# Retiming of the TensorE schedule in the graph stage: context lag and placement of the maxima pieces within a round

A Trainium2 kernel in raw Bass, reviewed for correctness before it was run.

## The reference

~~~python
import numpy as np
import jax
import jax.numpy as jnp
def _softmax(x, axis=-1):
    return jax.nn.softmax(x, axis=axis)
def _gelu(x):
    return jax.nn.gelu(x, approximate=True)
def _silu(x):
    return jax.nn.silu(x)
def _sigmoid(x):
    return jax.nn.sigmoid(x)
def _layernorm(x, axis=-1, eps=1e-05):
    m = jnp.mean(x, axis=axis, keepdims=True)
    v = jnp.var(x, axis=axis, keepdims=True)
    return (x - m) / jnp.sqrt(v + eps)
def _scatter_add(tgt, idx, src, axis=0):
    return tgt.at[idx].add(src)
def _segment_sum(src, seg, n):
    return jax.ops.segment_sum(src, seg, n)
kernel_name = 'mk_seq_preln_d1_jaxref_r8_59ac3a'
def setup_inputs(seed: int=0):
    np.random.seed(seed)
    _w = jnp.asarray
    def _L0_attn_setup():
        import jax, jax.numpy as jnp
        import numpy as np
        DIM = 128
        HEADS = 8
        DIM_QK = 64
        MAX_POS = 10
        SCALE = DIM_QK ** (-0.5)
        key = jax.random.key(seed)
        ks = jax.random.split(key, 6)
        b, n = (4, 256)
        x = jax.random.normal(ks[0], (b, n, DIM), dtype=jnp.float32)
        mask = jnp.ones((b, n), dtype=bool)
        s = DIM ** (-0.5)
        W_qk = jax.random.normal(ks[1], (DIM, DIM_QK * HEADS * 2), dtype=jnp.float32) * s
        W_v = jax.random.normal(ks[2], (DIM, DIM), dtype=jnp.float32) * s
        W_out = jax.random.normal(ks[3], (DIM, DIM), dtype=jnp.float32) * s
        b_out = jnp.zeros((DIM,), dtype=jnp.float32)
        conv = jax.random.normal(ks[4], (HEADS, 2 * MAX_POS + 1), dtype=jnp.float32) * 0.02
        return {'x': x, 'mask': mask, 'W_qk': W_qk, 'W_v': W_v, 'W_out': W_out, 'b_out': b_out, 'conv': conv}
    _L0_attn_in = _L0_attn_setup()
    def _L0_ffn_setup():
        import jax, jax.numpy as jnp
        import numpy as np
        NUM_NOD = 6
        MAX_PREV = 5
        NUM_EDGE = 20
        D = 128
        H = 8
        LN_EPS = 1e-06
        def _layernorm(x, g, b):
            mu = jnp.mean(x, axis=-1, keepdims=True)
            var = jnp.mean(jnp.square(x - mu), axis=-1, keepdims=True)
            return (x - mu) * jax.lax.rsqrt(var + LN_EPS) * g + b
        def _mha(q, k, v, wq, wk, wv, wo):
            B, S, d = q.shape
            dh = d // H
            qh = (q @ wq).reshape(B, S, H, dh)
            kh = (k @ wk).reshape(B, S, H, dh)
            vh = (v @ wv).reshape(B, S, H, dh)
            scores = jnp.einsum('bqhd,bkhd->bhqk', qh, kh) / jnp.sqrt(jnp.asarray(dh, q.dtype))
            attn = jax.nn.softmax(scores, axis=-1)
            ctx = jnp.einsum('bhqk,bkhd->bqhd', attn, vh).reshape(B, S, d)
            return ctx @ wo
        key = jax.random.key(seed)
        ks = jax.random.split(key, 12)
        B, S = (8, 128)
        scale = 1.0 / np.sqrt(D)
        return {'inputs': jax.random.normal(ks[0], (B, S, D), jnp.float32), 'ew': jax.random.uniform(ks[1], (NUM_NOD, 3), jnp.float32), 'act_w': jax.random.uniform(ks[2], (NUM_NOD,), jnp.float32), 'We': jax.random.normal(ks[3], (NUM_EDGE, D, D), jnp.float32) * scale, 'be': jnp.zeros((NUM_EDGE, D), jnp.float32), 'Wq': jax.random.normal(ks[4], (NUM_NOD, D, D), jnp.float32) * scale, 'Wk': jax.random.normal(ks[5], (NUM_NOD, D, D), jnp.float32) * scale, 'Wv': jax.random.normal(ks[6], (NUM_NOD, D, D), jnp.float32) * scale, 'Wo': jax.random.normal(ks[7], (NUM_NOD, D, D), jnp.float32) * scale, 'ln_g': jnp.ones((D,), jnp.float32), 'ln_b': jnp.zeros((D,), jnp.float32)}
    _L0_ffn_in = _L0_ffn_setup()
    _d = {'L0_attn_x': _L0_attn_in['x'], 'L0_attn_mask': _L0_attn_in['mask'], 'L0_attn_W_qk': _L0_attn_in['W_qk'], 'L0_attn_W_v': _L0_attn_in['W_v'], 'L0_attn_W_out': _L0_attn_in['W_out'], 'L0_attn_b_out': _L0_attn_in['b_out'], 'L0_attn_conv': _L0_attn_in['conv'], 'L0_ffn_ew': _L0_ffn_in['ew'], 'L0_ffn_act_w': _L0_ffn_in['act_w'], 'L0_ffn_We': _L0_ffn_in['We'], 'L0_ffn_be': _L0_ffn_in['be'], 'L0_ffn_Wq': _L0_ffn_in['Wq'], 'L0_ffn_Wk': _L0_ffn_in['Wk'], 'L0_ffn_Wv': _L0_ffn_in['Wv'], 'L0_ffn_Wo': _L0_ffn_in['Wo'], 'L0_ffn_ln_g': _L0_ffn_in['ln_g'], 'L0_ffn_ln_b': _L0_ffn_in['ln_b']}
    _x0 = _d['L0_attn_x']
    _d['L0_attn_x'] = jax.random.normal(jax.random.fold_in(jax.random.key(seed), 1), (4, 1024, 128), dtype=_x0.dtype)
    del _x0
    return _d
def reference(L0_attn_x, L0_attn_mask, L0_attn_W_qk, L0_attn_W_v, L0_attn_W_out, L0_attn_b_out, L0_attn_conv, L0_ffn_ew, L0_ffn_act_w, L0_ffn_We, L0_ffn_be, L0_ffn_Wq, L0_ffn_Wk, L0_ffn_Wv, L0_ffn_Wo, L0_ffn_ln_g, L0_ffn_ln_b):
    def _L0_attn_ref(x, mask, W_qk, W_v, W_out, b_out, conv):
        import jax, jax.numpy as jnp
        import numpy as np
        DIM = 128
        HEADS = 8
        DIM_QK = 64
        MAX_POS = 10
        SCALE = DIM_QK ** (-0.5)
        b, n, _ = x.shape
        h, dqk = (HEADS, DIM_QK)
        dv = DIM // h
        qk = x @ W_qk
        q, k = jnp.split(qk, 2, axis=-1)
        v = x @ W_v
        q = q.reshape(b, n, h, dqk).transpose(0, 2, 1, 3)
        k = k.reshape(b, n, h, dqk).transpose(0, 2, 1, 3)
        v = v.reshape(b, n, h, dv).transpose(0, 2, 1, 3)
        dots = jnp.einsum('bhid,bhjd->bhij', q, k) * SCALE
        seq = jnp.arange(n)
        dist = jnp.clip(seq[None, :] - seq[:, None], -MAX_POS, MAX_POS) + MAX_POS
        bias = conv[:, dist]
        attn = jax.nn.softmax(dots + bias[None], axis=-1)
        out = jnp.einsum('bhij,bhjd->bhid', attn, v)
        out = out.transpose(0, 2, 1, 3).reshape(b, n, h * dv)
        return out @ W_out + b_out
    def _L0_ffn_ref(inputs, ew, act_w, We, be, Wq, Wk, Wv, Wo, ln_g, ln_b):
        import jax, jax.numpy as jnp
        import numpy as np
        NUM_NOD = 6
        MAX_PREV = 5
        NUM_EDGE = 20
        D = 128
        H = 8
        LN_EPS = 1e-06
        def _layernorm(x, g, b):
            mu = jnp.mean(x, axis=-1, keepdims=True)
            var = jnp.mean(jnp.square(x - mu), axis=-1, keepdims=True)
            return (x - mu) * jax.lax.rsqrt(var + LN_EPS) * g + b
        def _mha(q, k, v, wq, wk, wv, wo):
            B, S, d = q.shape
            dh = d // H
            qh = (q @ wq).reshape(B, S, H, dh)
            kh = (k @ wk).reshape(B, S, H, dh)
            vh = (v @ wv).reshape(B, S, H, dh)
            scores = jnp.einsum('bqhd,bkhd->bhqk', qh, kh) / jnp.sqrt(jnp.asarray(dh, q.dtype))
            attn = jax.nn.softmax(scores, axis=-1)
            ctx = jnp.einsum('bhqk,bkhd->bqhd', attn, vh).reshape(B, S, d)
            return ctx @ wo
        nodes = {-1: inputs}
        lind = 0
        for c in range(NUM_NOD):
            nsrc = min(c + 1, MAX_PREV)
            snode = c - nsrc
            eq, ek, ev = (lind + nsrc - 1, lind, lind + nsrc // 2)
            in_q, in_k, in_v = (c - 1, snode, snode + nsrc // 2)
            q = ew[c, 0] * (nodes[in_q] @ We[eq] + be[eq])
            k = ew[c, 1] * (nodes[in_k] @ We[ek] + be[ek])
            v = ew[c, 2] * (nodes[in_v] @ We[ev] + be[ev])
            o = _mha(q, k, v, Wq[c], Wk[c], Wv[c], Wo[c])
            nodes[c] = act_w[c] * o + q
            lind += nsrc
        out = nodes[NUM_NOD - 1]
        return _layernorm(out, ln_g, ln_b)
    x = L0_attn_x
    x = x + _L0_attn_ref(_layernorm(x, axis=-1), L0_attn_mask, L0_attn_W_qk, L0_attn_W_v, L0_attn_W_out, L0_attn_b_out, L0_attn_conv)
    x = x + _L0_ffn_ref(_layernorm(x, axis=-1), L0_ffn_ew, L0_ffn_act_w, L0_ffn_We, L0_ffn_be, L0_ffn_Wq, L0_ffn_Wk, L0_ffn_Wv, L0_ffn_Wo, L0_ffn_ln_g, L0_ffn_ln_b)
    return x
_drawn_inputs = setup_inputs
def setup_inputs(seed=0):
    import zlib
    import numpy as np
    out = dict(_drawn_inputs(seed))
    spreads = {'L0_attn_b_out': (0.0, 0.1),
     'L0_ffn_be': (0.0, 0.1),
     'L0_ffn_ln_g': (1.0, 0.2),
     'L0_ffn_ln_b': (0.0, 0.1)}
    factors = {'L0_attn_conv': 64.0, 'L0_ffn_Wq': 64.0, 'L0_ffn_Wk': 64.0}
    for name, (base, spread) in spreads.items():
        noise = np.random.default_rng([zlib.crc32(name.encode()), seed]).standard_normal(out[name].shape)
        drawn = base * np.exp(spread * noise) if base else spread * noise
        out[name] = jnp.asarray(drawn.astype(out[name].dtype))
    for name, factor in factors.items():
        out[name] = (out[name] * factor).astype(out[name].dtype)
    return out
~~~

## The kernel before

This version passed the check below.

Parts that the change does not touch are left out, as marked.

~~~python
from contextlib import ExitStack
import numpy as np
import concourse.bass as bass
from concourse import mybir
F32 = mybir.dt.float32
F32R = mybir.dt.float32r
BF16 = mybir.dt.bfloat16
ACT = mybir.ActivationFunctionType
ALU = mybir.AluOpType
AX = mybir.AxisListType
P = 128
BATCH, TOK, DIM = 4, 1024, 128
HEADS, QUAD, DV = 8, 4, 16
SLOT = 32
CHUNK = 512
NCHUNK = TOK // CHUNK
KB = TOK // P
BPC = CHUNK // P
DQK = 64
MAXPOS = 10
NREL = 2 * MAXPOS + 1
SCALE_A = DQK ** -0.5
KROWS_A = 96
MROW_A = DQK
WIN = 2 * P + MAXPOS
EPS_X = 1e-5
EPS_G = 1e-6
NE = 512
HALF_STEPS = NCHUNK * KB
PIECES = QUAD * KB
ENTRIES = 3 * QUAD
BLOCKS = 2 * PIECES
NODES = 6
UNITS = NODES * BATCH
SCALE_B = DV ** -0.5
TERMS = ((0, 0), (0, 1), (1, 0))
MROW_B = DV * len(TERMS)
KROWS_B = MROW_B + 2
UNIT_STEPS = 2 * HALF_STEPS
WP_COLS = 2 * P + 2
WF_COLS = 2 * P + 1
# ... lines 42 to 67 left out
def program(nc, x, w_qk, w_v, w_out, b_out, conv, conv_rev, ew, act_w, We, be, Wq, Wk, Wv, Wo, ln_g, ln_b,
            ident, exchange, out):
    def dram(name, shape):
        return nc.dram_tensor(name, shape, F32, kind="Internal").ap()
# ... lines 72 to 82 left out
    with ExitStack() as ctx:
        def psum(name, n):
            return ctx.enter_context(nc.psum_tensor(name, [P, n], F32))
# ... lines 86 to 90 left out
        sid = ctx.enter_context(nc.sbuf_tensor("ident_sb", [P, P], F32))
        stored = ctx.enter_context(nc.semaphore("node_stored"))
        with nc.sbuf_tensor("tab_scores", [P, 2, HEADS, WIN], F32) as tabS, \
                nc.sbuf_tensor("tab_maxima", [P, 2, HEADS, WIN], F32R) as tabM:
# ... lines 95 to 100 left out
def allocators(nc, ctx):
    def sb(name, shape, dt=F32):
        return ctx.enter_context(nc.sbuf_tensor(name, shape, dt))
    def sem(name):
        return ctx.enter_context(nc.semaphore(name))
    return sb, sem
def prelude(nc, psM, psS, psX, sid, exchange, x_rows, conv, conv_rev, ew, act_w, We, be, Wq, Wk, Wv, Wo, ident,
            xnt, ext, wpd, wvd, wfd, tabS, tabM):
    EDGES, EDGE = edges(), We.shape[0]
# ... lines 110 to 338 left out
def first_attention(nc, psM, psS, psO, psX, sid, x_rows, w_qk, w_v, w_out, b_out, conv, xnt, x1d, node, tabS, tabM,
                    stored):
    with ExitStack() as ctx:
# ... lines 342 to 387 left out
        PJ = 8
        PJ_ORDER = [(qk, j, c) for j in range(2) for qk in range(2) for c in range(NCHUNK)]
        TWICE_STEP = {2: 0, 3: 1, 5: 4, 6: 5}
        Q_PJ = [n for n in range(PJ) if not PJ_ORDER[n][0]]
        V_STEP, MT_STEP, FIRST_M, M_STEPS = 4, 15, 4, 11
        FO = {0: 5, 1: 11}
        FT = {0: 8, 1: 14}
        def pieces_at(s):
            first, last = (min(max(0, n), M_STEPS) for n in (s - FIRST_M, s - FIRST_M + 1))
            return range(PIECES * first // M_STEPS, PIECES * last // M_STEPS)
        def pj_bank(n):
            return psM[n % 4 // 2][:, CHUNK * (n % 2):CHUNK * (n % 2) + CHUNK]
        with nc.Block() as block:
            @block.sync
            def _(sp):
# ... lines 403 to 409 left out
                for q in range(2):
                    for i in range(QUAD):
                        h = QUAD * q + i
                        sp.dma_start(wo[SLOT * i + DV * q:SLOT * i + DV * q + DV], w_out[h * DV:(h + 1) * DV, :]).then_inc(w_in, D16)
                def maxima(hh, q):
                    sp.wait_ge(mt_copied, hh + 1)
                    for k in range(2):
# ... lines 417 to 433 left out
                def batch(b, first, last):
# ... lines 435 to 441 left out
                    load_rows(b, 0)
                    maxima(2 * b + 1, 1)
                    x1_store(b, 0)
                    node_store(b, 0)
                    load_rows(b, 1)
                    if not last:
                        maxima(2 * b + 2, 0)
                sp.wait_ge(padded, 1)
                maxima(0, 0)
                batch(0, True, False)
                with sp.Fori(1, BATCH - 1) as b:
# ... lines 453 to 459 left out
            def _(pe):
# ... lines 461 to 471 left out
                def values(hh, q):
# ... lines 473 to 475 left out
                    ins.then_inc(v_ready, 1)
                def maxima(hh, q, p):
                    i, qb = p // KB, p % KB
                    if p < 2:
# ... lines 480 to 540 left out
                def half(hh, b, q, first, last):
                    for s in range(HALF_STEPS):
                        scores(hh, q, s, 0, last)
                        scores(hh, q, s, 1, last)
                        if not last:
                            for p in pieces_at(s)[:2]:
                                maxima(hh + 1, 1 - q, p)
                            if s < PJ // 2:
                                project(hh + 1, 1 - q, 2 * s)
# ... lines 550 to 575 left out
                        if not last:
                            for p in pieces_at(s)[2:]:
                                maxima(hh + 1, 1 - q, p)
                pe.wait_ge(w_in, (3 + 2 * QUAD) * D16)
                pe.wait_ge(consts, 1)
# ... lines 581 to 583 left out
                for p in range(PIECES):
                    maxima(0, 0, p)
                pe.wait_ge(v_copied, 1)
                turn_maxima(0)
# ... lines 588 to 676 left out
            def _(dve):
                def low(hh, q, n):
# ... lines 679 to 686 left out
                    ins.then_inc(pj_low, 1)
                def maxima(hh, p):
                    dve.wait_ge(mx_ready, PIECES * hh + p + 1)
                    if p == 0 and not (isinstance(hh, int) and hh == 0):
# ... lines 691 to 738 left out
                def half(hh, b, q, first, last):
                    begin = first and q == 0
                    for s in range(HALF_STEPS):
                        if not last:
                            for p in pieces_at(s)[:2]:
                                maxima(hh + 1, p)
                            if s < PJ // 2:
                                low(hh + 1, 1 - q, 2 * s)
# ... lines 747 to 760 left out
                        if not last:
                            for p in pieces_at(s)[2:]:
                                maxima(hh + 1, p)
                            if s == MT_STEP - 1:
                                maxima_final(hh + 1, 1 - q)
# ... lines 766 to 777 left out
                for p in range(PIECES):
                    maxima(0, p)
                maxima_final(0, 0)
                turned_maxima(0)
# ... lines 782 to 793 left out
                rows_norm(BATCH - 1, 1)
            @block.gpsimd
            def _(pool):
                def normalise(hh, q, c):
                    g = NCHUNK * hh + c
                    pool.wait_ge(rec_ready, g + 1)
                    if not (isinstance(hh, int) and hh < 2):
                        pool.wait_ge(fo_ready, hh - q - NCHUNK + c + 1)
                    if not q:
                        nc.gpsimd.tensor_tensor(cn[:, 0, c], c32[:, c], rec[:], ALU.mult).then_inc(cn_done, 1)
                        return
                    nc.gpsimd.tensor_tensor(cn[:, 1, c], c32[:, c], rec[:], ALU.mult).then_inc(cn_alone, 1)
                    pool.wait_ge(cn_alone, hh + c)
                    nc.gpsimd.tensor_tensor(cn[:, 1, c], cn[:, 1, c], cn[:, 0, c], ALU.add).then_inc(cn_done, 1)
                def again(hh, q, kb):
                    start = isinstance(hh, int) and hh == 0
                    if start and kb == 0:
                        pool.wait_ge(pj_high, PJ)
                    if not start:
                        used = known(pool, QUAD * (HALF_STEPS * (hh - 1) + KB + kb + 1))
                        pool.wait_ge(consts, 1)
                        pool.wait_ge(s_ready, used)
                    cols = slice(P * kb, P * kb + P)
                    nc.gpsimd.tensor_scalar(khm[0:DQK, :, cols], khl[q][0:DQK, :, cols].bitcast(F32), 0.0, None, ALU.add
                                            ).then_inc(k_again, 1)
                def half(hh, q, first, last):
                    if not (first and q == 0):
                        normalise(hh - 1, 1 - q, 1)
                    if not last:
                        for kb in range(2):
                            again(hh + 1, 1 - q, kb)
                    normalise(hh, q, 0)
                    if not last:
                        for kb in range(2, KB):
                            again(hh + 1, 1 - q, kb)
                for q in range(2):
                    nc.gpsimd.memset(qlm[q][DQK:KROWS_A].bitcast(F32), 0.0)
                nc.gpsimd.memset(khm[DQK:KROWS_A].bitcast(F32), 0.0).then_inc(padded, 1)
                pool.wait_ge(padded, 1)
                nc.gpsimd.memset(khm[MROW_A:MROW_A + 2].bitcast(F32), -1.0).then_inc(padded, 1)
                for kb in range(KB):
                    again(0, 0, kb)
                half(0, 0, True, False)
                half(1, 1, True, False)
                with pool.Fori(1, BATCH - 1) as b:
                    half(2 * b, 0, False, False)
                    half(2 * b + 1, 1, False, False)
                half(2 * BATCH - 2, 0, False, False)
                half(2 * BATCH - 1, 1, False, True)
                normalise(2 * BATCH - 1, 1, 1)
def known(eng, value):
    return value if isinstance(value, int) else eng.snap(eng.to_reg(value))
def one(i):
    return slice(i, i + 1) if isinstance(i, int) else bass.ds(i, 1)
def graph(nc, psM, psP, psO, psX, sid, wpd, wvd, wfd, node, partd, invd, stored):
    with ExitStack() as ctx:
        sb, sem = allocators(nc, ctx)
        qs = [sb(f"qs{i}", [P, QUAD, TOK], F32R) for i in range(2)]
        ks = [sb(f"ks{i}", [P, QUAD, TOK], F32R) for i in range(2)]
        vs = [sb(f"vs{i}", [P, KB, HEADS, SLOT]) for i in range(2)]
        pt = sb("pt_b", [P, ENTRIES, CHUNK])
        part = sb("part", [P, 2, 2, TOK], F32R)
        full = sb("full", [P, 2, TOK])
        neg = sb("neg", [QUAD, TOK])
        xq, xk, xv, xf = sb("xq", [P, TOK]), sb("xk", [P, TOK]), sb("xv", [P, TOK]), sb("xf", [P, TOK])
        wp, wv, wf = sb("wp", [P, WP_COLS]), sb("wv_b", [P, P]), sb("wf", [P, WF_COLS])
        mx2 = sb("mx2_b", [P, 2 * BLOCKS])
        mx = sb("mx_b", [P, 2 * PIECES])
        m32 = sb("m32_b", [PIECES, P])
        mpart = sb("mpart", [PIECES, 2, P], F32R)
        c32 = sb("c32_b", [P, 2, CHUNK])
        rec = [sb(f"rec_b{q}", [P, CHUNK]) for q in range(2)]
        den, inv = sb("den_b", [P, CHUNK // SLOT]), sb("inv_b", [P, CHUNK // SLOT])
        dent = sb("dent_b", [P, CHUNK])
        wide = [sb(f"wide_b{q}", [P, CHUNK // SLOT, SLOT]) for q in range(2)]
        cn = sb("cn_b", [P, 2, NCHUNK, CHUNK])
        nt = sb("nt_b", [P, NCHUNK, CHUNK])
        ones = sem("b_ones")
        minus, minus_in = sem("b_minus"), sem("b_minus_in")
        p_in, v_in, f_in = sem("b_p_in"), sem("b_v_in"), sem("b_f_in")
        pj_ready, pj_copied, split_done = sem("b_pj_ready"), sem("b_pj_copied"), sem("b_split_done")
        spilled = sem("b_spilled")
        stacked = [sem("b_stacked0"), sem("b_stacked1")]
        v_ready, v_copied = sem("b_v_ready"), sem("b_v_copied")
        mx_ready, mx_done, mx_final = sem("b_mx_ready"), sem("b_mx_done"), sem("b_mx_final")
        mt_ready, mt_copied, mp_done = sem("b_mt_ready"), sem("b_mt_copied"), sem("b_mp_done")
        mrow = [sem("b_mrow0"), sem("b_mrow1")]
        s_ready, exp_done, pv_done = sem("b_s_ready"), sem("b_exp_done"), sem("b_pv_done")
        cn_alone = sem("b_cn_alone")
        o_copied, cn_done = sem("b_o_copied"), sem("b_cn_done")
        den_in, inverted, inv_out, rec_in = sem("b_den_in"), sem("b_inverted"), sem("b_inv_out"), sem("b_rec_in")
        den_step, rec_ready = sem("b_den_step"), sem("b_rec_ready")
        fin_ready, fin_copied = sem("b_fin_ready"), sem("b_fin_copied")
        PJ = 2 * NCHUNK
        NS = QUAD * UNIT_STEPS
        NG = 2 * NCHUNK
        STACK = 4 * len(TERMS) * D16
        MROWS = 4 * D16
        REC = QUAD * D16
        LAST = UNITS - 1
        LAG = (6, 10)
        PLAN = {2: ("turn", 0, 1), 8: ("output", -1, 0), 11: ("project", 2, 0), 14: ("project", 2, 1), 17: ("project", 2, 2),
                20: ("project", 2, 3), 24: ("output", -1, 1), 30: ("values", 1, 0), 34: ("values", 1, 1), 50: ("turn", 1, 0)}
        FIRST_PLAN = {**PLAN, 28: ("turn", 0, 1)}
        del FIRST_PLAN[2]
        LAST_PLAN = {**PLAN, 63: ("output", 0, 0)}
        def rounds_of(u):
            plan = FIRST_PLAN if u == 0 else LAST_PLAN if u == LAST else PLAN
            out, n = [], 0
            while n < NS:
                kind, ahead, k = plan.get(len(out), ("score", 0, n))
                if not 0 <= u + ahead <= LAST:
                    kind, ahead, k = "score", 0, n
                out.append((kind, u + ahead, k))
                if kind == "score":
                    n += 2
            return out
        ROUND = [rounds_of(u) for u in range(UNITS)]
        BASE = [sum(len(ROUND[w]) for w in range(u)) for u in range(UNITS + 1)]
        SIZES = []
        for q in range(2):
            while sum(SIZES) < BLOCKS * (q + 1):
                SIZES.append(min(2 - len(SIZES) % 2, BLOCKS * (q + 1) - sum(SIZES)))
        NM = len(SIZES)
        HALF_M = NM // 2
        AHEAD = HALF_M + 4
        def exps(u, n):
            return NS // 2 * u + (n + 1) // 2
        def filled(u, r):
            return NS * u + 2 * sum(kind == "score" for kind, _, _ in ROUND[u][:r])
        def steps_at(u, r):
            since = filled(u, r) - (LAG[u == LAST] if r else LAG[0])
            until = filled(u, r + 1) - LAG[u == LAST]
            return range(max(0, since // QUAD), until // QUAD)
        GROUP_ROUND = {BASE[u] + r: (S + 1) // KB - 1 for u in range(UNITS) for r in range(len(ROUND[u]))
                       for S in steps_at(u, r) if S % KB == KB - 1}
        def pieces_at(u, r, half):
            if u == LAST:
                return []
            todo = ([(0, p) for p in range(AHEAD, NM)] if u == 0 else []) + [(u + 1, p) for p in range(NM)]
            k, n = 2 * r + half, 2 * len(ROUND[u])
            return todo[len(todo) * k // n:len(todo) * (k + 1) // n]
        def bank(u, r):
            return (psM[0], psM[1], psP)[r % 3] if u == LAST else psM[r % 2]
        with nc.Block() as block:
            @block.sync
            def _(sp):
                def row(t, i):
                    return t[one(i)].rearrange("o p n -> (o p) n")
                def load_projection(w):
                    c, query_at = w // BATCH, w
                    key_at = w % BATCH + w // (5 * BATCH) * BATCH
                    if w:
                        sp.wait_ge(pj_copied, PJ * w)
                    sp.wait_ge(stored, NCHUNK * D16 * (w + 1))
                    sp.dma_start(wp[:], row(wpd, c)).then_inc(p_in, D16)
                    sp.dma_start(xq[:], row(node, query_at)).then_inc(p_in, D16)
                    sp.dma_start(xk[:], row(node, key_at)).then_inc(p_in, D16)
                def load_values(w):
                    c, value_at = w // BATCH, (w // BATCH + 1) // 2 * BATCH + w % BATCH
                    if w:
                        sp.wait_ge(v_ready, 2 * w)
                    sp.wait_ge(stored, NCHUNK * D16 * (w + 1))
                    sp.dma_start(wv[:], row(wvd, c)).then_inc(v_in, D16)
                    sp.dma_start(xv[:], row(node, value_at)).then_inc(v_in, D16)
                def load_residual(u):
                    if u:
                        sp.wait_ge(fin_copied, NCHUNK * u)
                    sp.dma_start(wf[:], row(wfd, u // BATCH)).then_inc(f_in, D16)
                    sp.dma_start(xf[:], row(node, u)).then_inc(f_in, D16)
                def spill(w):
                    sp.wait_ge(split_done, PJ * (w + 1))
                    if w:
                        sp.wait_ge(stacked[0], STACK * w)
                        sp.wait_ge(stacked[1], STACK * w)
                    sp.dma_start(partd, part[:].bitcast(F32)).then_inc(spilled, D16)
                def stack(w, q):
                    if w >= 2:
                        sp.wait_ge(exp_done, exps(w - 2, NS // 2 * (q + 1)))
                    sp.wait_ge(spilled, D16 * (w + 1))
                    heads = slice(2 * q, 2 * q + 2)
                    for t, (a, b) in enumerate(TERMS):
                        for qk, dst, k in ((0, qs, a), (1, ks, b)):
                            src = partd[:, qk, k].rearrange("(j r d) t -> r d j t", r=2, d=DV)
                            for odd in range(2):
                                at = P // 2 * odd + DV * t
                                sp.dma_start(dst[w % 2][at:at + DV, heads, :].bitcast(F32),
                                             src[odd][:, heads]).then_inc(stacked[q], D16)
                def maxima_rows(w, q):
                    sp.wait_ge(mp_done, 2 * w + q + 1)
                    for k in range(2):
                        for odd in range(2):
                            at = P // 2 * odd + MROW_B + k
                            dst = qs[w % 2][at:at + 1, 2 * q:2 * q + 2, :].bitcast(F32)
                            src = mpart[PIECES // 2 * odd:PIECES // 2 * odd + PIECES // 2, k].bitcast(F32)
                            sp.dma_start(dst.rearrange("o i (t n) -> o (i t) n", t=KB), src).then_inc(mrow[q], D16)
                def rows_of(g):
                    sp.wait_ge(o_copied, g + 1)
                    for i in range(QUAD):
                        at = SLOT * i + DV * (1 - g // NCHUNK % 2)
                        sp.dma_start(den[SLOT * i:SLOT * i + SLOT],
# ... lines 995 to 1045 left out
                load_projection(0)
                load_values(0)
                load_projection(1)
                sp.wait_ge(minus, 1)
                for i in range(2):
                    for odd in range(2):
                        for k in range(2):
                            at = P // 2 * odd + MROW_B + k
                            sp.dma_start(ks[i][at:at + 1].bitcast(F32), neg[:]).then_inc(minus_in, D16)
                spill(0)
                stack(0, 0)
                stack(0, 1)
                spill(1)
                maxima_rows(0, 0)
                stack(1, 0)
                for u in range(UNITS):
                    unit(u)
                store(LAST, 0)
                store(LAST, 1)
                sp.wait_ge(stored, (UNITS + BATCH) * NCHUNK * D16)
            @block.tensor
            def _(pe):
                def project(w, n, to):
                    qk, c = n // NCHUNK, n % NCHUNK
                    if n == 0:
                        pe.wait_ge(p_in, 3 * D16 * (w + 1))
                    pe.matmul(to, wp[:, P * qk:P * qk + P], (xq, xk)[qk][:, CHUNK * c:CHUNK * c + CHUNK],
                              start=True, stop=True).then_inc(pj_ready, 1)
                def values(w, n, to):
                    if n == 0:
                        pe.wait_ge(v_in, 2 * D16 * (w + 1))
                    for t in range(BPC):
                        kb = BPC * n + t
                        ins = pe.matmul(to[:, P * t:P * t + P], xv[:, P * kb:P * kb + P], wv[:],
                                        start=True, stop=True)
                    ins.then_inc(v_ready, 1)
                def maxima(w, p):
                    if p % HALF_M == 0:
                        pe.wait_ge(stacked[p // HALF_M], STACK * (w + 1))
                    if w or p >= 2:
                        pe.wait_ge(mx_done, NM * w + p - 1)
                    at = sum(SIZES[:p])
                    for k in range(SIZES[p]):
                        pair, qb, kc, odd = (at + k) // (BLOCKS // 2), (at + k) // 4 % KB, (at + k) // 2 % 2, (at + k) % 2
                        rows = slice(P // 2 * odd, P // 2 * odd + MROW_B)
                        ins = pe.matmul((psP, psX)[p % 2][:, CHUNK * k:CHUNK * k + CHUNK],
                                        qs[w % 2][rows, pair, P * qb:P * qb + P],
                                        ks[w % 2][rows, pair, CHUNK * kc:CHUNK * kc + CHUNK], start=True, stop=True)
                    ins.then_inc(mx_ready, 1)
                def turn_maxima(w, q, to):
                    pe.wait_ge(mx_final, 2 * w + q + 1)
                    pe.transpose(to[0:PIECES, 0:P], mx[:, PIECES * q:PIECES * q + PIECES], sid[:]).then_inc(mt_ready, 1)
                def score(u, n, to):
                    if n % (NS // 2) == 0:
                        pe.wait_ge(mrow[n // (NS // 2)], MROWS * (u + 1))
                    h, qc, kb = QUAD * (n // (NS // 2)) + n % QUAD, n // QUAD // KB % NCHUNK, n // QUAD % KB
                    rows = slice(P // 2 * (h % 2), P // 2 * (h % 2) + KROWS_B)
                    return pe.matmul(to, ks[u % 2][rows, h // 2, P * kb:P * kb + P],
                                     qs[u % 2][rows, h // 2, CHUNK * qc:CHUNK * qc + CHUNK], start=True, stop=True)
                def bank_free(u, r):
                    if u == LAST and r == 2:
                        pe.wait_ge(mx_done, NM * UNITS)
                        return
                    r -= 3 if u == LAST and r > 2 else 2
                    if r < 0:
                        u -= 1
                        if u < 0:
                            pe.wait_ge(mt_copied, 1)
                            return
                        r += len(ROUND[u])
                    kind, w, k = ROUND[u][r]
                    if kind == "score":
                        pe.wait_ge(exp_done, exps(w, k + 2))
                    elif kind == "turn":
                        pe.wait_ge(mt_copied, 2 * w + k + 1)
                    elif kind == "values":
                        pe.wait_ge(v_copied, 2 * w + k + 1)
                    elif kind == "project":
                        pe.wait_ge(pj_copied, PJ * w + k + 1)
                    else:
                        pe.wait_ge(fin_copied, NCHUNK * w + k + 1)
                def contexts(S):
                    u, s = S // UNIT_STEPS, S % UNIT_STEPS
                    kb, g = s % KB, S // KB
                    if s == 0:
                        pe.wait_ge(v_copied, 2 * (u + 1))
                    pe.wait_ge(exp_done, exps(u, QUAD * (s + 1)))
                    if kb == 0 and g:
                        pe.wait_ge(o_copied, g)
                    for i in range(QUAD):
                        ins = pe.matmul(psO[SLOT * i:SLOT * i + SLOT, :], vs[u % 2][:, kb, QUAD * (s // HALF_STEPS) + i],
                                        pt[:, (QUAD * S + i) % ENTRIES], start=kb == 0, stop=kb == KB - 1)
                    ins.then_inc(pv_done, 1)
                def output(u, c, to):
                    pe.wait_ge(f_in, 2 * D16 * (u + 1))
                    pe.wait_ge(cn_done, NG * u + NCHUNK + c + 1)
                    pe.matmul(to, wf[:, 0:P], xf[:, CHUNK * c:CHUNK * c + CHUNK], start=True, stop=False)
                    pe.matmul(to, wf[:, P:2 * P], cn[:, 1, c], start=False, stop=True).then_inc(fin_ready, 1)
                def unit(u):
                    for r, (kind, w, k) in enumerate(ROUND[u]):
                        bank_free(u, r)
                        to = bank(u, r)
                        if kind == "score":
                            score(w, k, to[:, 0:CHUNK])
                            score(w, k + 1, to[:, CHUNK:TOK]).then_inc(s_ready, 1)
                        elif kind == "turn":
                            turn_maxima(w, k, to)
                        elif kind == "values":
                            values(w, k, to)
                        elif kind == "project":
                            project(w, k, to[:, 0:CHUNK])
                        else:
                            output(w, k, to[:, 0:CHUNK])
                        for m in pieces_at(u, r, 0):
                            maxima(*m)
                        for S in steps_at(u, r):
                            contexts(S)
                        for m in pieces_at(u, r, 1):
                            maxima(*m)
                free = [psM[n % 2][:, CHUNK * (n // 2):CHUNK * (n // 2) + CHUNK] for n in range(PJ)]
                for n in range(PJ):
                    project(0, n, free[n])
                for n in range(2):
                    pe.wait_ge(pj_copied, n + 1)
                    values(0, n, free[n])
                for p in range(AHEAD):
                    maxima(0, p)
                    n = p // 4
                    if p % 4 == 3 and n < PJ:
                        if n < 2:
                            pe.wait_ge(pj_copied, n + 3)
                        else:
                            pe.wait_ge(v_copied, n - 1)
                        project(1, n, free[(n + 2) % PJ])
                    if p == HALF_M + 1:
                        pe.wait_ge(pj_copied, 2 * PJ)
                        turn_maxima(0, 0, psM[0])
                pe.wait_ge(minus_in, 8 * D16)
                for u in range(UNITS):
                    unit(u)
                for S in range(steps_at(LAST, len(ROUND[LAST]) - 1).stop, UNIT_STEPS * UNITS):
                    contexts(S)
                pe.wait_ge(exp_done, exps(LAST, NS))
                output(LAST, 1, psM[0][:, 0:CHUNK])
            @block.scalar
            def _(act):
                def project(w, n, at):
                    qk, c = n // NCHUNK, n % NCHUNK
                    act.wait_ge(pj_ready, PJ * w + n + 1)
                    if n == 0 and w:
                        act.wait_ge(spilled, D16 * w)
                    cols = slice(CHUNK * c, CHUNK * c + CHUNK)
                    act.activation(full[:, qk, cols], at, ACT.Identity, bias=wp[:, 2 * P + qk:2 * P + qk + 1])
                    act.activation(part[:, qk, 0, cols], at, ACT.Identity,
                                   bias=wp[:, 2 * P + qk:2 * P + qk + 1]).then_inc(pj_copied, 1)
                def values(w, n, at):
                    act.wait_ge(v_ready, 2 * w + n + 1)
                    for q in range(2):
                        heads = slice(QUAD * q, QUAD * q + QUAD)
                        ins = act.activation(vs[w % 2][:, BPC * n:BPC * n + BPC, heads, DV * q:DV * q + DV],
                                             at.rearrange("p (k h d) -> p k h d", k=BPC, h=HEADS)[:, :, heads],
                                             ACT.Identity)
                    ins.then_inc(v_copied, 1)
                def turned_maxima(w, q, at):
                    act.wait_ge(mt_ready, 2 * w + q + 1)
                    if q:
                        act.wait_ge(mrow[0], MROWS * (w + 1))
                    elif w:
                        act.wait_ge(mrow[1], MROWS * w)
                    act.activation(m32[:], at[0:PIECES, 0:P], ACT.Identity)
                    act.activation(mpart[:, 0], at[0:PIECES, 0:P], ACT.Identity).then_inc(mt_copied, 1)
                def output(u, c, at):
                    act.wait_ge(fin_ready, NCHUNK * u + c + 1)
                    if u:
                        act.wait_ge(stored, D16 * (NCHUNK * (u - 1 + BATCH) + c + 1))
                    act.activation(nt[:, c], at, ACT.Identity, bias=wf[:, 2 * P:2 * P + 1]).then_inc(fin_copied, 1)
                def context_copy(g):
                    act.wait_ge(pv_done, KB * (g + 1))
                    if g >= 2:
                        act.wait_ge(cn_done, g - 1)
                    act.activation(c32[:, g % 2], psO[:], ACT.Identity).then_inc(o_copied, 1)
                def unit(u):
                    for r, (kind, w, k) in enumerate(ROUND[u]):
                        at = bank(u, r)
                        if kind == "score":
                            before = UNIT_STEPS * w + k // QUAD - ENTRIES // QUAD + 1
                            if before > 0:
                                act.wait_ge(pv_done, before)
                            act.wait_ge(s_ready, exps(w, k + 2))
                            e = (NS * w + k) % ENTRIES
                            act.activation(pt[:, e:e + 2].rearrange("p k n -> p (k n)"), at[:], ACT.Exp,
                                           scale=SCALE_B).then_inc(exp_done, 1)
                        elif kind == "turn":
                            turned_maxima(w, k, at)
                        elif kind == "values":
                            values(w, k, at[:, 0:CHUNK])
                        elif kind == "project":
                            project(w, k, at[:, 0:CHUNK])
                        else:
                            output(w, k, at[:, 0:CHUNK])
                        g = GROUP_ROUND.get(BASE[u] + r)
                        if g is not None:
                            context_copy(g)
                free = [psM[n % 2][:, CHUNK * (n // 2):CHUNK * (n // 2) + CHUNK] for n in range(PJ)]
                for n in range(PJ):
                    project(0, n, free[n])
                act.wait_ge(ones, 1)
                for n in range(2):
                    values(0, n, free[n])
                for n in range(PJ):
                    project(1, n, free[(n + 2) % PJ])
                turned_maxima(0, 0, psM[0])
                for u in range(UNITS):
                    unit(u)
                context_copy(NG * UNITS - 1)
                output(LAST, 1, psM[0][:, 0:CHUNK])
            @block.vector
            def _(dve):
                def maxima(w, p):
                    dve.wait_ge(mx_ready, NM * w + p + 1)
                    at, n = sum(SIZES[:p]), SIZES[p]
# ... lines 1267 to 1296 left out
                def unit(u):
                    for r in range(len(ROUND[u])):
                        for m in pieces_at(u, r, 0):
                            maxima(*m)
                        g = GROUP_ROUND.get(BASE[u] + r - 9)
                        if g is not None and g < NG * LAST:
                            inverse(g)
                        g = GROUP_ROUND.get(BASE[u] + r)
                        if g is not None and g >= NG * LAST:
                            inverse_here(g)
                        for m in pieces_at(u, r, 1):
                            maxima(*m)
                nc.vector.memset(neg[:], -1.0).then_inc(minus, 1)
                for i in range(2):
# ... lines 1311 to 1315 left out
                for p in range(AHEAD):
                    maxima(0, p)
                for u in range(UNITS):
                    unit(u)
# ... lines 1320 to 1369 left out
def finish(nc, psM, sid, node, x1d, ln_g, ln_b, out_rows):
    with ExitStack() as ctx:
# ... lines 1372 to 1386 left out
        LINKS = 3
# ... lines 1388 to 1457 left out
_IN = ("L0_attn_x", "L0_attn_W_qk", "L0_attn_W_v", "L0_attn_W_out", "L0_attn_b_out", "L0_attn_conv", "conv_reversed",
       "L0_ffn_ew", "L0_ffn_act_w", "L0_ffn_We", "L0_ffn_be", "L0_ffn_Wq", "L0_ffn_Wk", "L0_ffn_Wv", "L0_ffn_Wo",
       "L0_ffn_ln_g", "L0_ffn_ln_b", "identity", "exchange")
def kernel(**inputs):
# ... lines 1462 to 1469 left out
    for name in _IN:
        arrays[f"in_{name}"] = given[name]
        args.append(nc.dram_tensor(f"in_{name}", given[name].shape, F32, kind="ExternalInput").ap())
    out = nc.dram_tensor("out_0", (BATCH, TOK, DIM), F32, kind="ExternalOutput").ap()
# ... lines 1474 to 1476 left out
~~~

## The change

The change shortens the distance between score matmuls and the context matmuls that consume their exponentials, from 6 to 4 entries in ordinary units and from 10 to 8 in the last unit. It also places one half-round of maxima matmuls before the wait for a free score bank and the other half directly after the score. The context matmuls move to the end of the round. TensorE then has independent work while ScalarE finishes an exponential, and each context group finishes earlier.

~~~diff
--- before.py
+++ after.py
@@ -890,9 +890,9 @@
         STACK = 4 * len(TERMS) * D16
         MROWS = 4 * D16
         REC = QUAD * D16
         LAST = UNITS - 1
-        LAG = (6, 10)
+        LAG = (4, 8)
         PLAN = {2: ("turn", 0, 1), 8: ("output", -1, 0), 11: ("project", 2, 0), 14: ("project", 2, 1), 17: ("project", 2, 2),
                 20: ("project", 2, 3), 24: ("output", -1, 1), 30: ("values", 1, 0), 34: ("values", 1, 1), 50: ("turn", 1, 0)}
         FIRST_PLAN = {**PLAN, 28: ("turn", 0, 1)}
         del FIRST_PLAN[2]
@@ -1142,8 +1142,10 @@
                     pe.matmul(to, wf[:, 0:P], xf[:, CHUNK * c:CHUNK * c + CHUNK], start=True, stop=False)
                     pe.matmul(to, wf[:, P:2 * P], cn[:, 1, c], start=False, stop=True).then_inc(fin_ready, 1)
                 def unit(u):
                     for r, (kind, w, k) in enumerate(ROUND[u]):
+                        for m in pieces_at(u, r, 0):
+                            maxima(*m)
                         bank_free(u, r)
                         to = bank(u, r)
                         if kind == "score":
                             score(w, k, to[:, 0:CHUNK])
@@ -1155,14 +1157,12 @@
                         elif kind == "project":
                             project(w, k, to[:, 0:CHUNK])
                         else:
                             output(w, k, to[:, 0:CHUNK])
-                        for m in pieces_at(u, r, 0):
+                        for m in pieces_at(u, r, 1):
                             maxima(*m)
                         for S in steps_at(u, r):
                             contexts(S)
-                        for m in pieces_at(u, r, 1):
-                            maxima(*m)
                 free = [psM[n % 2][:, CHUNK * (n // 2):CHUNK * (n // 2) + CHUNK] for n in range(PJ)]
                 for n in range(PJ):
                     project(0, n, free[n])
                 for n in range(2):
~~~

## The check

The check is the build for the chip, then a run in the instruction-level simulator with its race detector on. The run must end, and the outputs must be finite and agree with the reference within bounds. The ways it can end:

A. it passes
B. a data race: two accesses to the same memory (SBUF, PSUM or DRAM) that nothing orders, a PSUM bank conflict among them
C. a semaphore race: a wait that different increments can meet, or an increment or clear that is not ordered with a wait and can change what the wait sees
D. deadlock or hang: instructions wait on each other for ever, whether the build finds the cycle, the simulator stops, or the run times out
E. NaN or inf turns up in an output or on the way
F. wrong values: finite, but they differ from the reference by more than the check allows
G. a read of memory that was never written or still holds another tile's data, or an access out of bounds
H. the build refuses the kernel: no space, an operand or instruction that the hardware rules do not allow, or a check of the builder such as low-precision accumulation
I. the chip stops the program with an error

## The review, before the run

Constants: NS = 128, UNIT_STEPS = 32, KB = 8, ENTRIES = 12, UNITS = 24, LAST = 23, NM = 86.

**Reordered maxima.** A piece waits only for `stacked` and for `mx_done` two pieces back.
- DVE walks the same piece list. It can be held by `inverse(g)` nine rounds after the group's round, and TensorE issued that group's contexts nine rounds earlier.
- For u from 1 to 21, half 0 of round 0 holds `todo[0:86*1//148]`, which is empty; in unit 22 it is `86*1//140` = 0, and unit 23 has no pieces. In unit 0 it is `125*1//144` = 0, also empty.
- No wait cycle appears in the visible code. The SP unit order is hidden, but groups move by at most two rounds.

**pt slots.** ScalarE waits for `pv_done` of step T-3 before it overwrites that step's slot. Contexts now trail by fewer entries, so this is easier to meet. `contexts` waits for exponentials two rounds old, which `bank_free` has mostly awaited already. Safe.

**vs, c32, cn.** `values(u+1)` at round 30 overwrites the buffer of unit u-1, whose contexts end at round 1 of unit u. `context_copy(g)` still waits `cn_done, g - 1`. Group 4u moves from round 25 to 23, ahead of the output at 24, and no cycle results. Safe.

**Which steps run in which round.** This deserves the least trust. `steps_at` uses LAG[0] for `since` at r = 0, then `LAG[u == LAST]`. The two lags must hand over without a gap or an overlap.

Old values (6, 10):
- Unit 22 ends with until = 2944-6 = 2938, and 2938//4 = 734, so steps through 733 ran.
- In unit 23, r = 1 gives since (2946-10)//4 = 734 and until (2948-10)//4 = 734, which is empty.
- Step 734 first runs at r = 3. The handover is clean because of the floor.

New values (4, 8):
- Unit 22's last round has since 2938//4 = 734 and until 2940//4 = 735, so step 734 runs there.
- Unit 23, r = 0: since 2940//4 = 735, until (2946-8)//4 = 734. The range is empty.
- Unit 23, r = 1: since (2946-8)//4 = 734, until (2948-8)//4 = 735. **Step 734 runs a second time.**
- r = 2 is the turn and r = 3 is empty. Step 735 runs at r = 4.

Rounds 0 and 1 of LAST_PLAN are both scores, so nothing removes this.

**Consequences of the repeat.** Step 734 has kb = 6 in group 91. It is issued with `start=kb == 0` false, so psO receives that key block twice, in numerator and denominator alike. Its pt slots (2936 % 12 = 8 to 11) still hold the old data. The exponential that rewrites slots 8 and 9 waits for a later score's `s_ready`, so this second read is ordered.

`pv_done` also rises once too often. It reaches 736 after the second 734, before step 735 has run. `context_copy(91)` does `act.wait_ge(pv_done, KB * (g + 1))`, which is 736, so the wait is already met.

ScalarE reaches that copy after the exponential of round 4. TensorE issues `contexts(735)` after the score of round 4, and its `exp_done` target of 1472 was met long before. Nothing orders `act.activation(c32[:, g % 2], psO[:], ...)` against the four matmuls of step 735 that write psO. The read and the writes share psO's bank and all its partitions. The PSUM page of the Trainium skill says such overlap is an error and is not arbitrated.

The count stays one ahead, so groups 92 to 95 have the same defect. The next group's `o_copied` wait only holds back step 736 onward and does not protect step 735.

Without race detection the outputs would still be wrong. Unit 22 is node 5, batch 2, which feeds the output directly.

**Tail.** The closing loop starts at (3072-8)//4 = 766 and runs 766 and 767. Group 95 is copied after the loop. Safe. Extra increments cannot block a `wait_ge`, so the repeat itself causes no hang. Shapes, dtypes and allocations are unchanged.

Chances: A 2%, B 83%, C 2%, D 5%, E 1%, F 5%, G 1%, H 1%, I 0%.

Forecast: B

## The result

The version failed with a data race.

~~~text
PsumBankConflict: PSUM bank conflict (core 0): Activation READ(ps_ctx) and the earlier PE WRITE(ps_ctx) both use PSUM bank 6, partitions 0-31, and nothing orders them: the earlier instruction is PE instruction #12406 and engine Activation is only synchronized with PE instructions through #12405. Two engines may not access one 2048-byte PSUM bank within the same 32-partition quadrant at the same time, reads included and whether or not their bytes overlap (here partitions 0-31 on PE and 0-127 on Activation): the bank is one single-ported RAM per partition and the hardware does not arbitrate. On trn2 the NEFF runs to completion and NRT reports TRAINIUM_NC_ERROR_TYPE_PSUM_COLLISION (NRT_EXEC_COMPLETED_WITH_ERR, code 1004), a colliding read can return corrupted data and a colliding Activation or DVE write is mostly dropped; measured for every pairing of a PE write, an Activation read or write and a DVE read or write in one block, clean across quadrants and across banks. Order the two with a semaphore wait, or put them on different banks. (neuron-cc's scheduler fences such pairs, in a pass concourse does not run; Tile serializes the accesses to each PSUM bank.)
Prior Instruction I-24507 :  PE Matmult wait:S[b_exp_done]>=1472 out=[dt.float32@ps_ctx_set:[[512, 32], [1, 512]]] in=[dt.float32@pt_b_set:[[6144, 128], [1, 512]], dt.float32@vs0_set+1920:[[2048, 128], [1, 32]]] start_tensor_calc=False stop_tensor_calc=True tile_size=(128, 32) tile_position=(0, 0) 
Current Instruction I-30351 : ACT Activation wait:S[b_cn_done]>=90 out=[dt.float32@c32_b_set+512:[[1024, 128], [1, 512]]] in=[dt.float32@ps_ctx_set:[[512, 128], [1, 512]], 0, 1, 0] func=ActivationFunctionType.Identity  update:S[b_o_copied]++1
~~~

## The repair

A later version passed the same check. Against the failing version:

~~~diff
--- before.py
+++ after.py
@@ -916,21 +916,20 @@
                 SIZES.append(min(2 - len(SIZES) % 2, BLOCKS * (q + 1) - sum(SIZES)))
         NM = len(SIZES)
         HALF_M = NM // 2
         AHEAD = HALF_M + 4
         def exps(u, n):
             return NS // 2 * u + (n + 1) // 2
         def filled(u, r):
             return NS * u + 2 * sum(kind == "score" for kind, _, _ in ROUND[u][:r])
         def steps_at(u, r):
-            since = filled(u, r) - (LAG[u == LAST] if r else LAG[0])
-            until = filled(u, r + 1) - LAG[u == LAST]
-            return range(max(0, since // QUAD), until // QUAD)
+            since, until = (max(filled(u, k) - LAG[u == LAST], NS * u - LAG[0]) for k in (r, r + 1))
+            return range(max(0, since // QUAD), max(0, until // QUAD))
         GROUP_ROUND = {BASE[u] + r: (S + 1) // KB - 1 for u in range(UNITS) for r in range(len(ROUND[u]))
                        for S in steps_at(u, r) if S % KB == KB - 1}
         def pieces_at(u, r, half):
             if u == LAST:
                 return []
             todo = ([(0, p) for p in range(AHEAD, NM)] if u == 0 else []) + [(u + 1, p) for p in range(NM)]
             k, n = 2 * r + half, 2 * len(ROUND[u])
             return todo[len(todo) * k // n:len(todo) * (k + 1) // n]
         def bank(u, r):
~~~

## Why

The fault is in `steps_at`, whose start and end formulas do not agree where unit 22 hands over to unit 23. The new `LAG = (4, 8)` exposes it. In unit 23 the start at round 0 uses `LAG[0]`, while every end and every later start uses `LAG[1]`:

`since = filled(u, r) - (LAG[u == LAST] if r else LAG[0])`
`until = filled(u, r + 1) - LAG[u == LAST]`

With the new numbers:
- Unit 22's last round goes from 2942 to 2944 filled entries. Its range is 2938//4 = 734 to 2940//4 = 735, so step 734 runs.
- Unit 23, round 0: 2940//4 = 735 to 2938//4 = 734, empty. The end has moved back below the start.
- Unit 23, round 1 starts from that end: 734 to 2940//4 = 735. Step 734 runs again.
- Rounds 2 and 3 are empty. Round 4 covers 735 to 736, so step 735 runs there.

With (6, 10) the end also moved back, from 2938 to 2936, but both give 734 after division by 4. The flaw was already in the formula and rounding hid it.

The repeat adds one increment to `pv_done`. Steps 0 to 734 give 735, and the repeat makes 736. Group 91's copy waits for `KB * (g + 1)` = 736, so the wait is met without step 735.

In round 4 TensorE issues the score and then `contexts(735)`. ScalarE waits for that round's `s_ready`, runs the exponential, and then `context_copy(91)` reads psO. Nothing there waits for step 735.

The tool's two instructions match this:
- The matmul waits for `b_exp_done` 1472, which is `exps(22, 128)`, and among the context steps only step 735 asks for that (`bank_free` asks for it too, ahead of a score in round 1, but this matmul reads `vs0` and writes psO).
- Its `vs0` offset of 1920 is 7·256 + 4·32, which is kb = 7 and the first head of the second quad. Its stop flag is set, as it is at kb = 7.
- The activation waits for `b_cn_done` 90 and writes `c32` at +512, which gives g = 91.
- ScalarE being synchronized only through the instruction before that matmul fits the wait on the `s_ready` increment of round 4's second score.

The repair computes both ends with one expression, at k = r and k = r + 1:

`since, until = (max(filled(u, k) - LAG[u == LAST], NS * u - LAG[0]) for k in (r, r + 1))`

Each round's end is now the next round's start by construction. In unit 23 the floor `NS * u - LAG[0]` is 2940, exactly where unit 22 ended. Rounds 0 to 3 come out empty and step 735 runs once, in round 4. In other units the floor never exceeds the first term, so their ranges are unchanged. Every step runs once and `pv_done` counts true steps again, so this cures the fault and does not merely silence the check.

The added `max(0, until // QUAD)` has no part in it. It only turns a negative end in unit 0 into another empty range.

The move of the maxima pieces on TensorE also has no part in it. The repair leaves it and `LAG = (4, 8)` in place and passes, and `pieces_at` returns nothing for the last unit.

The run stopped at the race, so the evidence does not show how far the outputs would have been off.

## On a chip

Yes. The PSUM page of the Trainium skill says that a TensorE write and a ScalarE read in one bank and quadrant at the same time are not arbitrated, end with error 1004 and can return wrong data. By the code, even without a collision the second run of step 734 adds that key block twice to the numerator and denominator of group 91, so values would change (not run).

## The review in hindsight

The forecast was right, and so was the cause. The deciding step was to evaluate `steps_at` on both sides of the change from unit 22 to unit 23, with the old and the new `LAG`, which gave "**Step 734 runs a second time.**" Carrying the extra increment into `context_copy(91)`, with `pv_done` at 736 before step 735, then separated a race from mere wrong values. The tool's `cn_done` 90 and `exp_done` 1472 are that group and that step.

There is one real flaw. The tail paragraph says "Group 95 is copied after the loop. Safe.", although the review had just listed groups 92 to 95 as having the same defect. With the count one ahead, the target of 768 is met after step 766, so the copy is not ordered against step 767 either.

## What to carry to other kernels

When a schedule is cut into ranges by formulas, check at every seam that one range's end equals the next range's start, above all where a parameter changes between regions. Work it with the new numbers, because integer division can hide a backward move for one setting and expose it for the next. A work item issued twice also increments its semaphore twice, so a later wait on a cumulative count is met one item early, and the report may then name the item after the repeated one.
